# A change to a kernel

A Trainium2 kernel in raw Bass. Each change is traced through the code before it is run; then its result is given, and at the end why.

## The inputs

From the reference program:

~~~python
kernel_name = 'mk_gnn_preln_d4_gnn_r8_953ea3'
~~~

The reference program's inputs, by name, type and shape:

~~~text
x: float32 [12500, 16]
src: int32 [400000]
dst: int32 [400000]
edge_attr_8: float32 [400000, 8]
node_vec1: float32 [12500, 1]
L0_gnn_W1: float32 [16, 96]
L0_gnn_a_src1: float32 [3, 32]
L0_gnn_a_dst1: float32 [3, 32]
L0_gnn_b1: float32 [96]
L0_gnn_W2: float32 [96, 32]
L0_gnn_a_src2: float32 [1, 32]
L0_gnn_a_dst2: float32 [1, 32]
L0_gnn_b2: float32 [32]
L0_gnn_Wf: float32 [32, 16]
L0_gnn_bf: float32 [16]
L1_gnn_W1: float32 [64, 32]
L1_gnn_b1: float32 [64]
L1_gnn_W2: float32 [16, 64]
L1_gnn_b2: float32 [16]
L2_gnn_W_msg_tp: float32 [16, 8, 16]
L2_gnn_W_msg_lin: float32 [16, 16]
L2_gnn_W_upd_tp: float32 [16, 16, 16]
L2_gnn_W_upd_lin: float32 [16, 16]
L3_gnn_pre_w1: float32 [16, 256]
L3_gnn_pre_b1: float32 [256]
L3_gnn_pre_w2: float32 [256, 256]
L3_gnn_pre_b2: float32 [256]
L3_gnn_conv_w: float32 [256, 256]
L3_gnn_conv_b: float32 [256]
L3_gnn_post_w1: float32 [512, 256]
L3_gnn_post_b1: float32 [256]
L3_gnn_post_w2: float32 [256, 16]
L3_gnn_post_b2: float32 [16]
~~~

## The kernel

This version passes the check below. Parts that the changes do not touch are left out, as marked.

~~~python
from contextlib import ExitStack
import concourse.bass as bass
from concourse import mybir
F32 = mybir.dt.float32
I32 = mybir.dt.int32
BF16 = mybir.dt.bfloat16
F16 = mybir.dt.float16
ALU = mybir.AluOpType
ACT = mybir.ActivationFunctionType
AX = mybir.AxisListType
ds = bass.ds
P = 128
# ... lines 13 to 24 left out
HID = 256
# ... lines 26 to 35 left out
def bcast(ap, shape):
    return ap.to_broadcast(shape)
class Chain:
    def __init__(self, eng, sem, base=0):
        self.eng, self.sem, self.base, self.n = eng, sem, base, 0
# ... lines 41 to 57 left out
class Kernel:
# ... lines 59 to 62 left out
    def sb(self, name, shape, dt=F32, ctx=None):
        self.uid += 1
        return (ctx or self.ctx).enter_context(self.nc.sbuf_tensor(f"{name}_{self.uid}", shape, dt))
# ... lines 66 to 68 left out
    def sem(self, name, ctx):
        self.uid += 1
        s = ctx.enter_context(self.nc.semaphore(f"{name}_{self.uid}"))
        if s.num in self.sem_seen:
            self.sem_old.append(s)
        self.sem_seen.add(s.num)
        return s
# ... lines 76 to 86 left out
    def setup(self):
        nc, t = self.nc, self.t
        sb = self.sb
# ... lines 90 to 104 left out
        self.tail = sb("last_rows", [P, HID])
# ... lines 106 to 985 left out
    def layer0(self):
        nc, t = self.nc, self.t
        F2 = 32
        with ExitStack() as c:
# ... lines 990 to 998 left out
            s_w, s_v, s_z = (self.sem(n, c) for n in ("weights_in", "dve_chain", "cleared"))
            row = lambda ap, n, p: bcast(ap.rearrange("(a n) -> a n", a=1), [p, n])
            with self.block() as block:
                @block.sync
                def _(sp):
# ... lines 1004 to 1011 left out
                    for dst, src in loads:
                        sp.dma_start(dst, src).then_inc(s_w, 16)
                    sp.wait_ge(s_w, 16 * len(loads))
# ... lines 1015 to 1062 left out
            s_b = self.sem("biased", c)
            with self.block() as block:
                @block.vector
                def _(v):
                    v.tensor_tensor(S2, S2, bcast(b2[:].unsqueeze(1), [P, NT, F2]), ALU.add).then_inc(s_b, 1)
# ... lines 1068 to 1075 left out
        sb, sem = (lambda n, s, d=F32: self.sb(n, s, d, c)), (lambda n: self.sem(n, c))
# ... lines 1077 to 1115 left out
        sb, sem = (lambda n, s, d=F32: self.sb(n, s, d, c)), (lambda n: self.sem(n, c))
# ... lines 1117 to 1263 left out
    def layer1(self):
# ... lines 1265 to 1267 left out
        with ExitStack() as c:
# ... lines 1269 to 1276 left out
            with ExitStack() as c2:
# ... lines 1278 to 1281 left out
                s_w, s_v, s_z, s_a, s_x = (self.sem(n, c2) for n in ("weights_in", "dve_chain", "cleared", "degree_ready", "root_ready"))
                with self.block() as block:
# ... lines 1284 to 1303 left out
                    def _(sp):
# ... lines 1305 to 1321 left out
                        with nc.allow_non_contiguous_dma(reason="small weights, transposed as they are loaded"):
                            for dst, src in loads:
                                sp.dma_start(dst, src).then_inc(s_w, 16)
                        sp.wait_ge(s_w, 16 * len(loads))
# ... lines 1326 to 1657 left out
    def layer2(self):
# ... lines 1659 to 1661 left out
        with ExitStack() as c:
# ... lines 1663 to 1667 left out
            with ExitStack() as c2:
                T17 = self.sb("T17", [P, NT, W], F32, c2)
                s_w, s_v = (self.sem(n, c2) for n in ("weights_in", "dve_chain"))
# ... lines 1671 to 1673 left out
                with self.block() as block:
                    @block.sync
                    def _(sp):
                        for dst, src in loads:
                            sp.dma_start(dst, src).then_inc(s_w, 16)
                        sp.wait_ge(s_w, 16 * len(loads))
                    @block.vector
                    def _(v):
# ... lines 1682 to 1684 left out
                        v.wait_ge(s_w, 16 * len(loads))
# ... lines 1686 to 1882 left out
                            v.wait_ge(s_vt, k * 2 - 1)
                            v.tensor_tensor(o.E8[:], bcast(self.iota_f[:, 0:8].unsqueeze(1), [P, o.mt, 8]),
                                            bcast(o.H8[:].unsqueeze(2), [P, o.mt, 8]), ALU.is_equal).then_inc(s_vt, 1)
                            v.wait_ge(s_vt, k * 2)
                            self.split(v, w, VT[:], parts)
                        else:
                            v.sem_inc(s_v, 2 * PARTS - 1)
                            w.n += 2 * PARTS - 1
                        self.src_bits(v, w, o, srcc[:, SC:CH], b)
                        for q in range(GR):
                            n = min(4, CH - 4 * q)
                            r = (b + q) % 2
                            if not first(k, 1) or q >= 2:
                                v.wait_ge(s_t, k * GR + (q - 1))
                            v.tensor_tensor(PM[r][:, 0:n], bcast(XF[b][:, 4 * q:4 * q + n, :].unsqueeze(3), [P, n, D, NE_]),
                                            bcast(EA[b][:, 4 * q:4 * q + n, :].unsqueeze(2), [P, n, D, NE_]), ALU.mult).then_inc(s_pm, 1)
                            for g in range(GS):
                                if need[g] == q:
                                    self.equal(v, o, k, b, g)
                            if not first(k, 1):
                                for i in tiles[q]:
                                    if i % ACCS == 0:
                                        self.lane_values(v, o, k - 1, 1 - b, i // ACCS, parts)
                                    self.onehot_dve(v, o, k - 1, 1 - b, i)
                        v.wait_ge(s_pm, k * GR + GR)
                        v.sem_inc(s_used, 1)
                        if first(k, 1):
                            K[0] = w.n
                        assert w.n == K[0]
                    chunks(v, NCH, 3, compute)
                    k, b = NCH - 1, (NCH - 1) % 2
                    v.wait_ge(s_ms, NCH * GR)
                    v.tensor_copy(VT[:], VAL[:, SC:CH, :]).then_inc(s_vt, 1)
                    v.wait_ge(s_vt, NCH * 2 - 1)
                    v.tensor_tensor(o.E8[:], bcast(self.iota_f[:, 0:8].unsqueeze(1), [P, o.mt, 8]),
                                    bcast(o.H8[:].unsqueeze(2), [P, o.mt, 8]), ALU.is_equal).then_inc(s_vt, 1)
                    v.wait_ge(s_vt, NCH * 2)
                    last = Chain(v, s_v, w0.n + NCH * K[0])
                    self.split(v, last, VT[:], parts)
                    for i in range(MT2):
                        if i % ACCS == 0:
                            self.lane_values(v, o, k, b, i // ACCS, parts)
                        self.onehot_dve(v, o, k, b, i)
                    self.keep_sums(v, o, keep, turn)
    def layer3(self):
        nc, t = self.nc, self.t
        with ExitStack() as c:
            sb = lambda n, s: self.sb(n, s, F32, c)
            self.qtab = self.dram("message_table", (NP, HID))
            self.hidden = self.dram("hidden", (NT // 2, P, 2 * 2 * P))
            rows = [self.dram(f"message_rows{h}", (E + 1, HID // 2)) for h in range(2)]
            b = {n: sb(n, [P, 2]) for n in ("pre_b1", "pre_b2", "post_b1")}
            rowb = {"conv_b": sb("conv_b", [1, HID]), "post_b2": sb("post_b2", [1, D])}
            ones = sb("ones", [1, P])
            pw2 = sb("post_w2", [P, 2, D])
            s_w, s_o = self.sem("weights_in", c), self.sem("ones_ready", c)
            halves = lambda ap: ap.rearrange("(k p) m -> p k m", p=P)
            with self.block() as block:
                @block.sync
                def _(sp):
                    loads = [(b[n][:], t[f"L3_gnn_{n}"].rearrange("(m p) -> p m", p=P)) for n in b]
                    loads += [(rowb[n][:], t[f"L3_gnn_{n}"].rearrange("(a n) -> a n", a=1)) for n in rowb]
                    loads.append((pw2[:], halves(t["L3_gnn_post_w2"])))
                    with nc.allow_non_contiguous_dma(reason="small biases, a value per partition"):
                        for dst, src in loads:
                            sp.dma_start(dst, src).then_inc(s_w, 16)
                    sp.wait_ge(s_w, 16 * len(loads))
                @block.vector
                def _(v):
                    v.memset(ones[:], 1.0).then_inc(s_o, 1)
            self.message_table(b, rowb, ones)
            self.message_sums(rows, b, rowb, ones)
            self.output(b, rowb, ones, pw2, rows)
    def message_table(self, b, rowb, ones):
        nc, t = self.nc, self.t
        groups = NT // 2
        with ExitStack() as c:
            sb, sem, ps = (lambda n, s: self.sb(n, s, F32, c)), (lambda n: self.sem(n, c)), (lambda n: self.ps(n, [P, 2, 2 * P], c))
            w1 = sb("pre_w1", [D, HID])
            w2 = sb("pre_w2", [P, 2, HID])
# ... lines 1963 to 1968 stand in the diff
            p0, p1, p2, p3 = (ps(f"ps{i}") for i in range(4))
            s_w, s_s, s_p, s_t, s_h, s_1, s_a1, s_2, s_a2, s_3, s_q = (sem(n) for n in (
                "weights_in", "staged", "pe_passed", "transposed", "hT_copied", "first_ready", "hidden1_ready", "second_ready",
                "hidden2_ready", "conv_ready", "messages_ready"))
            s_sp = sem("sp_passed")
            s_ho = [sem(f"hidden_out{i}") for i in range(2)]
            s_qo = [sem(f"messages_out{i}") for i in range(2)]
            halves = lambda ap: ap.rearrange("(k p) m -> p k m", p=P)
            tabv = self.qtab.rearrange("(p t) w -> p t w", p=P)
            hidv = self.hidden.rearrange("g p x -> p g x")
            with self.block() as block:
                @block.sync
# ... lines 1981 to 1986 stand in the diff
                        sp.sem_inc(s_sp, 1)
                        sp.dma_start(hidv[:, ds(at, 1), :], a2[i][:].rearrange("p m n -> p (m n)").unsqueeze(1)).then_inc(s_ho[i], 16)
                        sp.wait_ge(s_q, n_q)
                        sp.sem_inc(s_sp, 1)
                        sp.dma_start(tabv[:, ds(at2, 2), :], q[i][:]).then_inc(s_qo[i], 16)
                    chunks(sp, groups, 3, store)
                    for i in range(2):
                        n = (groups + 1 - i) // 2
                        sp.wait_ge(s_ho[i], 16 * n)
                        sp.wait_ge(s_qo[i], 16 * n)
                @block.gpsimd
                def _(pool):
                    def stage(g, i):
                        if not first(g, 2):
                            pool.wait_ge(s_t, g - 1)
                        pool.tensor_copy(xs[i][:], self.H[:, ds(g * 2, 2), :]).then_inc(s_s, 1)
                    chunks(pool, groups, 3, stage)
                @block.tensor
                def _(pe):
                    pe.wait_ge(s_w, 48)
                    def turn(g, i):
                        pe.wait_ge(s_s, g + 1)
                        if not first(g, 1):
                            pe.wait_ge(s_h, g)
                        pe.sem_inc(s_p, 1)
                        for j in range(2):
                            last = pe.transpose(p0[0:D, 0, j * P:(j + 1) * P], xs[i][:, j, :], self.ident[:])
                        last.then_inc(s_t, 1)
                    def one(g):
                        pe.wait_ge(s_h, g + 1)
                        if not first(g, 1):
                            pe.wait_ge(s_a1, 2 * g)
                        for m in range(2):
                            last = pe.matmul(p1[:, m, :], w1[:, m * P:(m + 1) * P], hT[:], start=True, stop=True)
                        last.then_inc(s_1, 1)
                    def product(g, i):
                        more = not (isinstance(g, int) and g == groups - 1)
                        if more:
                            turn(g + 1, 1 - i)
                        pe.wait_ge(s_a1, 2 * g + 2)
                        if not first(g, 1):
                            pe.wait_ge(s_a2, 2 * g)
                        for m in range(2):
                            for k in range(2):
                                last = pe.matmul(p2[:, m, :], w2[:, k, m * P:(m + 1) * P], a1[:, k, :], start=k == 0, stop=k == 1)
                        last.then_inc(s_2, 1)
                        if more:
                            one(g + 1)
                        pe.wait_ge(s_a2, 2 * g + 2)
                        if not first(g, 1):
# ... lines 2037 to 2044 stand in the diff
                    chunks(pe, groups, 2, product, tail=1)
                @block.scalar
                def _(a):
                    def copy(g, i):
                        a.wait_ge(s_t, g + 1)
                        if not first(g, 1):
                            a.wait_ge(s_1, g)
                        nc.scalar.activation(hT[:], p0[0:D, 0, :], ACT.Copy).then_inc(s_h, 1)
                        a.wait_ge(s_1, g + 1)
                        if not first(g, 1):
                            a.wait_ge(s_2, g)
                        for m in range(2):
                            nc.scalar.activation(a1[:, m, :], p1[:, m, :], ACT.Relu, bias=b["pre_b1"][:, m:m + 1]).then_inc(s_a1, 1)
# ... lines 2058 to 2063 stand in the diff
                            v.wait_ge(s_ho[i], (g - i) * 8)
                            v.wait_ge(s_3, g - 1)
                        for m in range(2):
                            v.tensor_scalar(a2[i][:, m, :], p2[:, m, :], b["pre_b2"][:, m:m + 1], None, ALU.add).then_inc(s_a2, 1)
# ... lines 2068 to 2074 stand in the diff
        RING = 4
        count = EP // SUB
        HALF = HID // 2
        PX, HB = 6, 3
        PC = SUB - PX
        HE = HB * P
        FIRST = CODES // 2 + 1
        assert PX == 2 * HB and (count - RING - 1) % RING == 0
        with ExitStack() as c:
            sb, sem = (lambda n, s, d=F32: self.sb(n, s, d, c)), (lambda n: self.sem(n, c))
            IX = [sb(f"src_index{b}", [P, SUB], I32) for b in range(RING)]
            G = [sb(f"gathered{b}", [P, SUB, HID]) for b in range(RING)]
            SM = [sb(f"same{b}", [P, SUB]) for b in range(RING)]
            TB = sb("table_parts", [P, PARTS, CODES, P], BF16)
            CO = sb("code_onehot", [P, CODES, PX * P], BF16)
            CR = [sb(f"code_rows{i}", [P, PX, 2, P], F16) for i in range(2)]
            MK = [sb(f"masked{h}", [P, HE]) for h in range(2)]
            HS = [sb(f"hidden{h}", [P, 2, HE]) for h in range(2)]
            W1R = sb("pre_w1_by_lane", [P, HID])
            w2, wc, WC = (sb(n, [P, 2, HID]) for n in ("pre_w2", "conv_w", "edge_w"))
            brow, bpart, bsel = sb("edge_b", [PARTS, HID]), sb("edge_b_parts", [PARTS, PARTS, HID], BF16), sb("edge_b_rows", [PARTS, 2, HID], BF16)
            one16 = sb("ones_bf", [PARTS, P], BF16)
            cid, cidi = sb("code_of", [P, CODES]), sb("code_of_int", [P, CODES], I32)
            hid, hidi = sb("lane_of", [P, 1]), sb("lane_of_int", [P, 1], I32)
            TF = G[RING - 1][:].rearrange("p c f -> p (c f)")[:, 0:CODES * P].rearrange("p (t x) -> p t x", t=CODES)
            w2T = HS[0][:].rearrange("p k e -> p (k e)")[:, 0:4 * P]
            gp = [self.ps(f"lanes_ps{h}", [P, 512], c) for h in range(2)]
            hp = [self.ps(f"hidden_ps{m}", [P, 512], c) for m in range(2)]
            op = [[self.ps(f"message_ps{h}_{i}", [P, 512], c) for i in range(2)] for h in range(2)]
            s_ix = [sem(f"index_in{b}") for b in range(RING)]
            s_o = [sem(f"rows_out{b}") for b in range(RING)]
            s_g = [self.dsem(f"gathered{b}") for b in range(RING)]
            s_cr = [sem(f"code_rows_in{i}") for i in range(2)]
            s_v, s_done, s_pass, s_sp = sem("dve_chain"), sem("rows_ready"), sem("pool_passed"), sem("sp_passed")
            (s_io, s_tz, s_fo, s_tf, s_tb, s_w, s_wp, s_wk, s_og, s_gp, s_mk, s_hid, s_re, s_out, s_ev) = (sem(x) for x in (
                "iota", "table_cleared", "features_out", "table_in", "table_split", "weights_in", "weights_multiplied", "weights_copied",
                "codes_ready", "lanes_ready", "masked_ready", "hidden_ready", "hidden_copied", "messages_ready", "messages_copied"))
            srcv = self.t["src"].rearrange("(p c) -> p c", p=P)
            outv = [r[0:E, :].rearrange("(p c) w -> p c w", p=P) for r in rows]
            crow = self.code_rows.rearrange("(o c) x -> o c x", o=1)
            feat = self.dram("edge_features", (NP, D))
            halves = lambda ap: ap.rearrange("(k p) m -> p k m", p=P)
            peel = RING
            turn = lambda k, b, per: (k // RING + 1) * per if isinstance(k, int) else k * (per // RING) + (per - b * (per // RING))
            last_k = lambda k: isinstance(k, int) and k == count - 1
            with self.block() as block:
                @block.sync
                def _(sp):
                    def prepare():
                        sp.dma_start(feat.rearrange("(p t) d -> p t d", p=P), self.H[:]).then_inc(s_fo, 16)
                        for dst, src in ((w2[:], halves(t["L3_gnn_pre_w2"])), (wc[:], halves(t["L3_gnn_conv_w"]))):
                            sp.dma_start(dst, src).then_inc(s_w, 16)
                        for h in range(8):
                            sp.dma_start(W1R[h * D:(h + 1) * D, :], t["L3_gnn_pre_w1"]).then_inc(s_w, 16)
                        sp.wait_ge(s_fo, 16)
                        sp.wait_ge(s_tz, 1)
                        for t_ in range(CODES):
                            m = min(P, Q8 - t_ * P)
                            sp.dma_start(TF[0:m, t_, :].rearrange("p (h f) -> p h f", f=D),
                                         feat[t_ * 8 * P:(t_ * P + m) * 8, :].rearrange("(p h) f -> p h f", h=8)).then_inc(s_tf, 16)
                    def load(k, b):
                        at, stored, done = held(sp, k * SUB, turn(k, b, 32) - 32, k - (RING - 2))
                        if not first(k, RING):
                            sp.wait_ge(s_o[b], stored)
                            sp.sem_inc(s_sp, 1)
                            sp.wait_ge(s_done, done)
                            sp.sem_inc(s_sp, 1)
                        elif k == RING - 1:
                            sp.wait_ge(s_tb, 1)
                        sp.dma_start(IX[b][:], srcv[:, ds(at, SUB)]).then_inc(s_ix[b], 16)
                        if first(k, 1):
                            prepare()
                            return
                        at, masked = held(sp, k * SUB + PC, 2 * k - 4)
                        if not first(k, 3):
                            sp.wait_ge(s_mk, masked)
                            sp.sem_inc(s_sp, 1)
                        sp.dma_start(CR[b % 2][:].rearrange("p c a e -> p c (a e)"),
                                     bcast(crow[:, ds(at, PX), :], [P, PX, 2 * P])).then_inc(s_cr[b % 2], 16)
                    chunks(sp, count, peel, load, RING, 1)
# ... lines 2155 to 2166 left out
                def _(v):
# ... lines 2168 to 2187 left out
                    w0(v.tensor_copy(bsel[:], bcast(brow[:].unsqueeze(1), [PARTS, 2, HID])))
# ... lines 2189 to 2229 left out
                def _(pe):
                    pe.wait_ge(s_w, 16 * 10)
# ... lines 2232 to 2235 left out
                    for j in range(2):
                        pe.matmul(op[0][1][0:PARTS, 0:HID], bcast(b1["pre_b2"][:, j:j + 1], [P, PARTS]), wc[:, j, :], start=j == 0, stop=False)
                    pe.matmul(op[0][1][0:PARTS, 0:HID], ones[0:1, 0:PARTS], rowb["conv_b"][:], start=False, stop=True)
                    pe.wait_ge(s_wk, 1)
                    for k in range(2):
                        for j in range(2):
                            last = pe.matmul(op[0][0][:, k * HID:(k + 1) * HID], w2T[:, (2 * j + k) * P:(2 * j + k + 1) * P], wc[:, j, :],
# ... lines 2243 to 2246 left out
                    def pick(k, b):
# ... lines 2248 to 2265 left out
                        for h in range(2):
# ... lines 2267 to 2269 left out
                            for j in range(HB):
                                to = op[h][j // 2][:, j % 2 * HID:(j % 2 + 1) * HID]
                                for m in range(2):
                                    pe.matmul(to, HS[h][:, m, j * P:(j + 1) * P], WC[:, m, :], start=m == 0 and j != 1, stop=False, skip_group_check=True)
                                if j:
                                    n = 2 if j == 1 else 1
                                    last = pe.matmul(op[h][j // 2][:, 0:n * HID], one16[:], bsel[:, 0:n, :], start=False, stop=True,
# ... lines 2277 to 2280 left out
                def _(a):
# ... lines 2282 to 2284 left out
                    nc.scalar.activation(brow[:], op[0][1][0:PARTS, 0:HID], ACT.Copy)
                    nc.scalar.activation(WC[:].rearrange("p k m -> p (k m)"), op[0][0][:], ACT.Copy).then_inc(s_wk, 1)
                    def store(k, b):
                        at = k * SUB if isinstance(k, int) else a.snap(k * SUB)
                        nb = (b + 1) % RING
                        if not last_k(k):
# ... lines 2291 to 2297 left out
                            for h in range(2):
# ... lines 2299 to 2305 left out
                                nc.scalar.activation(G[nb][:, col:col + 2, :], op[h][0][:].rearrange("p (a f) -> p a f", f=HID), ACT.Relu)
                                nc.scalar.activation(G[nb][:, col + 2, :], op[h][1][:, 0:HID], ACT.Relu).then_inc(s_ev, 1)
# ... lines 2308 to 2315 left out
    def output(self, b, rowb, ones, pw2, rows):
        nc, t = self.nc, self.t
        groups = NT // 2
        with ExitStack() as c:
            sb, sem, ps = (lambda n, s, d=F32: self.sb(n, s, d, c)), (lambda n: self.sem(n, c)), (lambda n: self.ps(n, [P, 2, 2 * P], c))
            w1 = sb("post_w1", [P, 4, HID])
            EI = [sb(f"end_index{i}", [P, 2], I32) for i in range(2)]
            AG = [sb(f"sums{i}", [P, 2, HID]) for i in range(2)]
# ... lines 2324 to 2328 left out
            s_w, s_ei, s_t, s_aT, s_1, s_z, s_2, s_th, s_x, s_out, s_p = (sem(n) for n in (
# ... lines 2330 to 2335 left out
            with self.block() as block:
                @block.sync
                def _(sp):
                    sp.dma_start(w1[:], t["L3_gnn_post_w1"].rearrange("(k p) m -> p k m", p=P)).then_inc(s_w, 16)
# ... lines 2340 to 2365 left out
                def _(pe):
                    pe.wait_ge(s_w, 16)
# ... lines 2368 to 2375 left out
                    def product(g, i):
# ... lines 2377 to 2390 left out
                        for j in range(2):
                            for k in range(2):
                                pe.matmul(p2[:, 0, j * D:(j + 1) * D], z[:, k, j * P:(j + 1) * P], pw2[:, k, :], start=k == 0, stop=False)
                            last = pe.matmul(p2[:, 0, j * D:(j + 1) * D], ones[:], rowb["post_b2"][:], start=False, stop=True)
# ... lines 2395 to 2432 left out
_INS = ['x', 'src', 'dst', 'edge_attr_8', 'L0_gnn_W1', 'L0_gnn_a_src1', 'L0_gnn_a_dst1', 'L0_gnn_b1', 'L0_gnn_W2',
        'L0_gnn_a_src2', 'L0_gnn_a_dst2', 'L0_gnn_b2', 'L0_gnn_Wf', 'L0_gnn_bf', 'L1_gnn_W1', 'L1_gnn_b1', 'L1_gnn_W2',
        'L1_gnn_b2', 'L2_gnn_W_msg_tp', 'L2_gnn_W_msg_lin', 'L2_gnn_W_upd_tp', 'L2_gnn_W_upd_lin', 'L3_gnn_pre_w1',
        'L3_gnn_pre_b1', 'L3_gnn_pre_w2', 'L3_gnn_pre_b2', 'L3_gnn_conv_w', 'L3_gnn_conv_b', 'L3_gnn_post_w1',
# ... lines 2437 to 2452 left out
~~~

## The check

Each version is built for the chip and then run in the instruction-level simulator with its race detector on. The run must end, and the outputs must be finite and agree with the reference within bounds. A version can fail by a data race, a semaphore race, a deadlock, NaN or inf, wrong values, a read of memory that it has not written, or a refusal by the build. The simulator fills memory that was never written with NaN and refuses most reads of bytes that still belong to an earlier tile. The race detector takes semaphore waits and drains, with what follows from them, as order. Queue order serves between TensorE's matmuls and transposes, except in the row-tile case below; on another engine it does not order a compute instruction's write after an earlier compute instruction's read, whatever the distance. It also counts as data races, when nothing orders them, two engines on one PSUM bank and 32-partition quadrant, reads included; two matmuls from different row tiles of one tiling mode into one bank and quadrant; and two Pool instructions in which different Q7 cores both read or both write the same 16 partitions, the cores being counted from each operand's start partition. A wait on an engine's compute instruction covers its earlier compute instructions. Most reads of SBUF or PSUM bytes last written under another tensor's name are refused, padding included.

## Change 1, to the kernel above

~~~diff
--- before.py
+++ after.py
@@ -1963,6 +1963,8 @@
             wc = sb("conv_w", [P, 2, HID])
             xs = [sb(f"staged{i}", [P, 2, D]) for i in range(2)]
             hT = sb("hT", [D, 2 * P])
+            cb = sb("conv_b_rows", [P, HID])
+            s_b = sem("bias_added")
             a1 = sb("hidden1", [P, 2, 2 * P])
             a2 = [sb(f"hidden2_{i}", [P, 2, 2 * P]) for i in range(2)]
             q = [sb(f"messages{i}", [P, 2, HID]) for i in range(2)]
@@ -1981,6 +1983,7 @@
                 def _(sp):
                     for dst, src in ((w1[:], t["L3_gnn_pre_w1"]), (w2[:], halves(t["L3_gnn_pre_w2"])), (wc[:], halves(t["L3_gnn_conv_w"]))):
                         sp.dma_start(dst, src).then_inc(s_w, 16)
+                    sp.dma_start(cb[:], bcast(t["L3_gnn_conv_b"].rearrange("(a n) -> a n", a=1), [P, HID])).then_inc(s_w, 16)
                     def store(g, i):
                         at, at2, n_a2, n_q = held(sp, g * 1, g * 2, 2 * g + 2, g + 1)
                         sp.wait_ge(s_a2, n_a2)
@@ -2037,8 +2040,7 @@
                             pe.wait_ge(s_q, g)
                         for j in range(2):
                             for k in range(2):
-                                pe.matmul(p3[:, j, :], a2[i][:, k, j * P:(j + 1) * P], wc[:, k, :], start=k == 0, stop=False)
-                            last = pe.matmul(p3[:, j, :], ones[:], rowb["conv_b"][:], start=False, stop=True)
+                                last = pe.matmul(p3[:, j, :], a2[i][:, k, j * P:(j + 1) * P], wc[:, k, :], start=k == 0, stop=k == 1)
                         last.then_inc(s_3, 1)
                     turn(0, 0)
                     one(0)
@@ -2058,6 +2060,7 @@
                     chunks(a, groups, 3, copy)
                 @block.vector
                 def _(v):
+                    v.wait_ge(s_w, 64)
                     def evac(g, i):
                         v.wait_ge(s_2, g + 1)
                         if not first(g, 2):
@@ -2068,7 +2071,9 @@
                         v.wait_ge(s_3, g + 1)
                         if not first(g, 2):
                             v.wait_ge(s_qo[i], (g - i) * 8)
-                        v.tensor_scalar(q[i][:], p3[:], 0.0, None, ALU.max).then_inc(s_q, 1)
+                        v.tensor_tensor(q[i][:], p3[:], bcast(cb[:].unsqueeze(1), [P, 2, HID]), ALU.add).then_inc(s_b, 1)
+                        v.wait_ge(s_b, g + 1)
+                        v.tensor_scalar(q[i][:], q[i][:], 0.0, None, ALU.max).then_inc(s_q, 1)
                     chunks(v, groups, 3, evac)
     def message_sums(self, rows, b1, rowb, ones):
         nc, t = self.nc, self.t
~~~

### Trace

1. Hunks in order.
 - SBUF gains `cb` [128, 256] F32 (1 KiB per partition), and there is a new semaphore `s_b`.
 - SP issues a fourth DMA that broadcasts `L3_gnn_conv_b` into `cb`, with +16 on `s_w`.
 - PE: the third product into `p3` loses its `ones` × `conv_b` matmul, and `stop` moves to `k == 1`.
 - DVE waits for `s_w` 64 before its loop.
 - DVE evacuation becomes an add of `p3` and `cb` into `q[i]` (+1 `s_b`), a wait for `s_b` at g + 1, then a max in place (+1 `s_q`).

2. Legality and source of `cb`. The source is a 256-element row broadcast to [128, 256], with the inner dimension contiguous. It is the same form as `bcast(crow[:, ds(at, PX), :], [P, PX, 2 * P])`. Each destination element is named once. The growth is 1 KiB, so no space sum is needed.

3. Does the shorter PE group still start and stop correctly? For j=0, k=0 has start=True and k=1 has stop=True; j=1 then does likewise on columns 256..511 of the same 2 KiB bank. The start at j=1 clears bits only, and the j=0 group has no matmul left, so its data stands. `last` is the j=1, k=1 matmul, and it still carries `s_3`. `ones` and `rowb["conv_b"]` are simply not read here any more, and no wait was removed with them.

4. DVE add: `p3[:]` is [128, 2, 256] in PSUM, and `cb` is SBUF expanded along the middle dimension. There is one PSUM tensor input, as the Trainium skill on PSUM requires, and the output is fp32 in SBUF. The operation is legal.

5. Is the in-place max ordered after the add? For g=0 the add raises `s_b` to 1 and the wait is for 1; g=1 waits for 2; a middle trip g waits for g + 1; the last, groups − 1, waits for groups. There is one increment per trip on one engine, so `v.wait_ge(s_b, g + 1)` closes the read after write.

6. Buffers reused across trips. Before overwriting `q[i]`, for g ≥ 2, DVE waits `v.wait_ge(s_qo[i], (g - i) * 8)`: g=2, i=0 needs 16, one store; g=3, i=1 needs 16. SP stores `q[i]` after `s_q` reaches g + 1, which the max raises, so the store sees the final value. PE rewrites `p3` after `pe.wait_ge(s_q, g)`; the max follows the add through `s_b`, so the add's PSUM read is covered.

7. Now `s_w`. Its increments in this block are w1 16, w2 16, wc 16, and now cb 16, making 64. All four are issued by SP back to back with no wait between them. DVE waits for 64, the whole total, so `cb` is complete before the add.

8. PE's line stands outside the hunks and is unchanged: `pe.wait_ge(s_w, 48)`. Before the change 48 was the total, so only all three loads could meet it. Now 48 is three quarters of 64. Can something other than w1, w2 and wc meet it? With `cb` landed, w1 + w2 + cb reaches 48 while `wc` is still moving; w2 + wc + cb reaches it without `w1`.

9. Does SP's issue order close this? The Trainium skill on DMA states that completion is not FIFO per issuing engine. It also says two DMAs in flight on one semaphore can pass a wait through the later one's early increments, and only the full count is safe. `cb`, 128 KiB written, is issued right behind `wc`, also 128 partitions × 2 KiB, so overlap is expected.

10. Does any later wait on PE cover the weights? `turn` waits for `s_s` from Pool and `s_h` from ACT; `one(0)` waits for `s_h` ≥ 1 and then reads `w1`; `product` waits for `s_a1` and then reads `w2`. For g=0, `wc` comes after `s_a2` ≥ 2. DVE raises `s_a2` only after its own `s_w` ≥ 64, so `wc` is in fact ordered through DVE. `w1` and `w2` have no such path: their reads precede any DVE signal. PE's reads of those two rest on the ambiguous 48.

11. Weighing: the bias arithmetic, the in-place max, the store and the PSUM reuse all hold. The fault is the wait for 48 on a semaphore that four unordered DMAs raise to 64. It is present on every schedule, since different sets of increments can meet the wait. The unordered reads of `w1` and `w2` follow from it as a possible data race, ranked second because the wait comes first on PE. The forecast is a semaphore race at `pe.wait_ge(s_w, 48)`.

Verdict before the run: it fails with a semaphore race (chance of passing: 6 in 100).

### Result

The version failed with a semaphore race.

~~~text
SemaphoreRace: PE (I-45885) waits for semaphore $140 weights_in_765 >= 48, which can be met by SP (I-45763) (incremented it to 16), SP (I-45764) (incremented it to 32), SP (I-45765) (incremented it to 48) and also by SP (I-45764) (incremented it to 32), SP (I-45765) (incremented it to 48), SP (I-45766) (incremented it to 64): on hardware the wait may pass after either.
~~~

## Trying a fix

Step 8 found this fault. `weights_in_765` is `s_w`; I-45763 to I-45765 load `w1`, `w2` and `wc`, and I-45766 is the added `cb` load that raises the total to 64. PE's 48 must become 64, the count DVE already uses.

~~~diff
--- before.py
+++ after.py
@@ -2007,5 +2007,5 @@
                 @block.tensor
                 def _(pe):
-                    pe.wait_ge(s_w, 48)
+                    pe.wait_ge(s_w, 64)
                     def turn(g, i):
                         pe.wait_ge(s_s, g + 1)
~~~

Four loads add 16 each, so only all four together meet 64, and `w1`, `w2` and `wc` have landed before any PE read. SP issues them all before its first wait, so no deadlock arises. The `s_b` count, the store and the reuse of `q[i]` and `p3` hold on recount. What remains is a fault elsewhere that the stopped run hid, such as in a loop's semaphore handling, and that seems unlikely. Chance of passing: 93 in 100.

The patched version passed the check.

The pass confirms that a wait for 64 removes the semaphore race and that the check finds no second fault behind it; the patched version was not run on a chip. The patch cures the fault. It orders slightly more than PE needs: PE's first transposes now also wait for `cb`, which PE never reads. A semaphore of its own for `cb`, with DVE waiting on it and PE still waiting for 48 on `s_w`, would avoid that. The other added lines stay.

## Why change 1 failed

The DMA page of the Trainium skill gives the rule: completion is not FIFO per issuing engine, and a later DMA's early increments can fill an earlier one's count. Before the change 48 was the full total, which alone protected PE's reads.

A chip could be harmed (not run). In the first trip PE reads `w1` and `w2` after waits on `s_h` and `s_a1`, neither of which is shown to wait for the weight loads, so it could read weights that have not landed. `wc` is read only after `s_a2`, which DVE raises after its own wait for 64.

The trace in hindsight. The forecast was right. Step 8 decided it, with step 9 ruling out issue order. The result settles the doubt of steps 8 and 9 by naming a set that includes the fourth DMA. The possible data race on the first reads of `w1` and `w2`, named in steps 10 and 11, is not in the message; the patched version does not have it, since PE there waits for all 64. Its pass also bears out the bias add, the in-place max and the `q` and `p3` reuse, closed in steps 3 to 6, as far as the simulator goes.

To carry over. When a change adds a DMA that increments a semaphore already in use, recount every wait on it, unedited ones on other engines included: unless the new increment is ordered after that wait, or after the loads that the wait counted, a wait at the old total can now be met without one of the loads it guarded.
